# A change to a kernel

A Trainium2 kernel in Tile. Each change is traced through the code before it is run; then its result is given, and at the end why.

## The inputs

The reference program's inputs, by name, type and shape:

~~~text
x: float32 [8, 100, 512]
ctx_1024: float32 [8, 722, 512]
mask_BxS2_bk0: bool [8, 722]
g_xattn: float32 [2]
g_ffn: float32 [2]
L0_xattn_ln_x_g: float32 [512]
L0_xattn_ln_x_b: float32 [512]
L0_xattn_ln_l_g: float32 [512]
L0_xattn_ln_l_b: float32 [512]
L0_xattn_Wq: float32 [512, 1024]
L0_xattn_Wkv: float32 [512, 2048]
L0_xattn_Wout: float32 [1024, 512]
L0_xattn_ln_o_g: float32 [512]
L0_xattn_ln_o_b: float32 [512]
L0_ffn_router_w: float32 [512, 4]
L0_ffn_router_b: float32 [4]
L0_ffn_w1: float32 [4, 512, 2048]
L0_ffn_w3: float32 [4, 512, 2048]
L0_ffn_w2: float32 [4, 2048, 512]
L1_xattn_Wq: float32 [512, 512]
L1_xattn_bq: float32 [512]
L1_xattn_Wk: float32 [512, 512]
L1_xattn_bk: float32 [512]
L1_xattn_Wv: float32 [512, 512]
L1_xattn_bv: float32 [512]
L1_xattn_Wo: float32 [512, 512]
L1_xattn_bo: float32 [512]
L1_ffn_Wg: float32 [8, 512]
L1_ffn_W1: float32 [8, 1024, 512]
L1_ffn_W2: float32 [8, 1024, 512]
L1_ffn_W3: float32 [8, 512, 1024]
~~~

## The kernel

This version passes the check below. Parts that the changes do not touch are left out, as marked.

~~~python
from contextlib import ExitStack
import concourse.bass as bass
import concourse.tile as tile
from concourse import mybir
from concourse._compat import with_exitstack
from concourse.masks import make_identity
FP = mybir.dt.float32
U8 = mybir.dt.uint8
I32 = mybir.dt.int32
AF = mybir.ActivationFunctionType
ALU = mybir.AluOpType
AX = mybir.AxisListType
PSUM = bass.MemoryType.PSUM
P = 128
B = 8
S = 100
D = 512
KC = D // P
NT = B * S
HALF = NT // 2
CTX = 722
KEYS = CTX + S
KH = KEYS // 2
H0, D0 = 16, 64
IN0 = H0 * D0
H1, D1 = 16, 32
STRIDE = 16
M1 = CTX // STRIDE
E0, F0 = 4, 2048
E1, F1 = 8, 1024
FG = 512
EPS = 1e-5
# ... lines 33 to 42 stand in the diff
NKT = len(KT_)
V_XG, V_XB, V_LG, V_LB, V_BQ, V_BK = range(6)
R_OG, R_OB, R_BV, R_BO = range(4)
@with_exitstack
def flamingo_gated(
    ctx: ExitStack,
    tc: tile.TileContext,
    x: bass.AP,
    ctx_in: bass.AP,
    ctx_heads: bass.AP,
    mask: bass.AP,
    gates_in: bass.AP,
    vecs_p: bass.AP,
    vecs_r: bass.AP,
# ... lines 57 to 61 left out
    f0_w1: bass.AP,
    f0_w3: bass.AP,
    f0_w2: bass.AP,
# ... lines 65 to 69 left out
    f1_w1: bass.AP,
    f1_w2: bass.AP,
    f1_w3: bass.AP,
    out: bass.AP,
):
    nc = tc.nc
    const = ctx.enter_context(tc.tile_pool(name="const", bufs=1))
    state = ctx.enter_context(tc.tile_pool(name="state", bufs=1))
    small = ctx.enter_context(tc.tile_pool(name="small", bufs=4))
    dram = ctx.enter_context(tc.tile_pool(name="dram", bufs=1, space=bass.MemoryType.DRAM))
    ident = const.tile([P, P], FP, name="ident")
    make_identity(nc, ident)
    neg_half = const.tile([P, 8], FP, name="neg_half")
    nc.gpsimd.memset(neg_half, -0.5)
    m8 = const.tile([B, CTX], U8, name="m8")
    nc.scalar.dma_start(m8, mask)
    xs = []
    for b in range(B):
        xb = state.tile([S, D], FP, tag=f"x{b}", name=f"x{b}")
        nc.sync.dma_start(xb, x[b])
        xs.append(xb)
    vp = const.tile([P, 6, KC], FP, name="vp")
    nc.sync.dma_start(vp, vecs_p)
    gt = const.tile([P, 4], FP, name="gt")
# ... lines 94 to 96 left out
    t_ffn = [gt[:, 2:3], gt[:, 3:4]]
    def row(i, name, n=S, pool=const):
        t = pool.tile([n, D], FP, name=name)
        nc.sync.dma_start(t, vecs_r[i].partition_broadcast(n))
        return t
    bv = row(R_BV, "bv", M1)
    bo = row(R_BO, "bo")
    nc.vector.tensor_scalar_mul(bo, bo, t_attn[1][:S])
    rb = const.tile([S, E0], FP, name="rb")
    nc.sync.dma_start(rb, router_b.partition_broadcast(S))
    rw = const.tile([P, KC, E0], FP, name="rw")
    nc.sync.dma_start(rw, router_w.rearrange("(kc p) e -> p kc e", p=P))
    wg = const.tile([P, KC, E1], FP, name="wg")
    nc.sync.dma_start(wg, f1_wg.rearrange("(kc p) e -> p kc e", p=P))
    ones = const.tile([P, P], FP, name="ones")
    nc.gpsimd.memset(ones, 1.0)
    below = const.tile([P, P], FP, name="below")
    nc.gpsimd.affine_select(
# ... lines 115 to 150 stand in the diff
        for i in range(e):
            nc.gpsimd.memset(r[:, :, i : i + 1], float(e - i))
        ranks[e] = r
    def stats(src, n, mv, i):
        st = small.tile([P, 6], FP, tag="st", name="st", bufs=8)
        nc.vector.bn_stats(st[:n], src)
        nc.vector.bn_aggr(mv[:n, i, :], st[:n])
    def rstd(mv, n, i, k=1):
        v = mv[:n, i : i + k, 1:2]
        nc.gpsimd.tensor_scalar(v, v, EPS, None, ALU.add)
        nc.gpsimd.tensor_tensor(v, v, neg_half[:n, :k].unsqueeze(2), ALU.pow)
    def normalize(dst, src, mv, n, i):
        nc.vector.tensor_scalar(
            dst, src, mv[:n, i, 0:1], mv[:n, i, 1:2], ALU.subtract, ALU.mult
        )
    wpool = tc.alloc_tile_pool(name="a_w", bufs=1)
    wq = wpool.tile([P, KC, IN0], FP, name="wq")
    wkv = wpool.tile([P, KC, 2 * IN0], FP, name="wkv")
    wo = wpool.tile([P, IN0 // P, D], FP, name="wo")
# ... lines 170 to 180 left out
    nc.gpsimd.iota(
        places, pattern=[[1, FEW]], base=0, channel_multiplier=0,
        allow_small_or_imprecise_dtypes=True,
    )
    lane = wpool.tile([P, 1], FP, name="lane")
    nc.gpsimd.iota(
        lane, pattern=[[0, 1]], base=0, channel_multiplier=1,
        allow_small_or_imprecise_dtypes=True,
    )
    index = wpool.tile([P, B], I32, name="index")
    counts = wpool.tile([P, B], FP, name="counts")
    most = wpool.tile([1, 1], I32, name="most")
    with ExitStack() as ph:
        prep = ph.enter_context(tc.tile_pool(name="p_w", bufs=1))
        ps_c = ph.enter_context(tc.tile_pool(name="p_ps", bufs=2, space=PSUM))
# ... lines 196 to 199 left out
        nc.vector.tensor_tensor_scan(cum, cum, zero, 0.0, ALU.add, ALU.add)
        idx = prep.tile([P, B], FP, name="idx")
        for b in range(B):
            pc = ps_c.tile([P, 2, 512], FP, tag="c", name="pc")
            half = CTX // 2
            for hf in range(2):
                nc.tensor.matmul(
                    pc[:, hf, :half],
                    ident[:B, b : b + 1].to_broadcast([B, P]),
# ... lines 209 to 213 left out
            nc.vector.tensor_scalar(
                le, pc[:, :, :half], lane, None, ALU.is_le, ALU.add,
                accum_out=idx[:, b : b + 1],
            )
            nc.scalar.copy(counts[:, b : b + 1], pc[:, 1, half - 1 : half])
            nc.vector.tensor_scalar(
                index[:, b : b + 1], idx[:, b : b + 1], float(CTX - 1), float(b * CTX),
                ALU.min, ALU.add,
            )
        top = prep.tile([1, 1], FP, name="top")
        nc.vector.tensor_reduce(top, counts[:1, :], AX.X, ALU.max)
        nc.vector.tensor_copy(most, top)
    few = nc.values_load(most, min_val=0, max_val=CTX)
    def project_out(b, oT, ps_mm, work):
        py = ps_mm.tile([P, 512], FP, tag="mm", name="py")
        for c in range(IN0 // P):
            nc.tensor.matmul(
                py[:S],
# ... lines 232 to 236 left out
        mv = small.tile([P, 1, 2], FP, tag="mv", name="mv", bufs=6)
        stats(py[:S], S, mv, 0)
        rstd(mv, S, 0)
        y = work.tile([S, D], FP, tag="y", name=f"y{b}")
        normalize(y, py[:S], mv, S, 0)
        nc.gpsimd.tensor_tensor(y, y, og, ALU.mult)
        nc.gpsimd.tensor_tensor(y, y, ob, ALU.add)
        nc.gpsimd.tensor_tensor(xs[b], xs[b], y, ALU.add)
    def attend_to_all():
        ph = ExitStack()
        ld = ph.enter_context(tc.tile_pool(name="a_ld", bufs=3))
        kvp = ph.enter_context(tc.tile_pool(name="a_kv", bufs=1))
        work = ph.enter_context(tc.tile_pool(name="a_work", bufs=2))
        ps_mm = ph.enter_context(tc.tile_pool(name="a_mm", bufs=3, space=PSUM))
        ps_s = ph.enter_context(tc.tile_pool(name="a_s", bufs=1, space=PSUM))
        ps_t = ph.enter_context(tc.tile_pool(name="a_t", bufs=2, space=PSUM))
        ps_o = ph.enter_context(tc.tile_pool(name="a_o", bufs=1, space=PSUM))
        def prepare(b):
# ... lines 255 to 258 left out
            nc.gpsimd.tensor_scalar(bias[:, :CTX], m8, BIG, -BIG, ALU.mult, ALU.add)
            nc.gpsimd.memset(bias[:, CTX:], 0.0)
            for g0 in (0, 4):
                group = CT[g0 : g0 + 4]
                base = group[0][0]
                width = sum(n for _, n in group)
                xns = []
                for i, (t0, n) in enumerate(group):
                    ct = ld.tile([P, D], FP, tag="ct", name=f"ct{b}_{g0 + i}", bufs=6)
                    nc.sync.dma_start(ct[:n], ctx_in[b, t0 : t0 + n, :])
                    mv = small.tile([P, 1, 2], FP, tag="mv", name="mv", bufs=6)
                    stats(ct[:n], n, mv, 0)
                    rstd(mv, n, 0)
                    normalize(ct[:n], ct[:n], mv, n, 0)
                    xns.append(ct)
                for kc in range(KC):
                    pt = ps_mm.tile([P, 512], FP, tag="mm", name="pt_c")
                    for ct, (t0, n) in zip(xns, group):
                        nc.tensor.transpose(
                            pt[:, t0 - base : t0 - base + n],
                            ct[:n, bass.ts(kc, P)],
                            ident[:n, :n],
                        )
                    nc.scalar.activation(
                        kvT[:, kc, base : base + width],
                        pt[:, :width],
# ... lines 285 to 288 left out
            la = ld.tile([S, D], FP, tag="la", name=f"la{b}", bufs=1)
            mv = small.tile([P, 1, 2], FP, tag="mv", name="mv", bufs=6)
            stats(xs[b], S, mv, 0)
            rstd(mv, S, 0)
            normalize(la, xs[b], mv, S, 0)
            mv = small.tile([P, 1, 2], FP, tag="mv", name="mv", bufs=6)
            stats(la, S, mv, 0)
            rstd(mv, S, 0)
            normalize(la, la, mv, S, 0)
            pt = ps_mm.tile([P, 512], FP, tag="mm", name="pt_l")
            for kc in range(KC):
                nc.tensor.transpose(
                    pt[:, bass.ts(kc, S)], la[:, bass.ts(kc, P)], ident[:S, :S]
                )
            for kc in range(KC):
                nc.vector.tensor_scalar(
                    kvT[:, kc, CTX:],
                    pt[:, bass.ts(kc, S)],
                    vp[:, V_LG, kc : kc + 1],
                    vp[:, V_LB, kc : kc + 1],
                    ALU.mult,
                    ALU.add,
# ... lines 311 to 330 left out
        def project_k(b, kvT, c):
            kT = work.tile([P, KEYS], FP, tag="kT", name=f"kT{b}_{c}", bufs=3)
# ... lines 333 to 344 left out
        def project_v(b, kvT, hf):
            v = kvp.tile([P, NKT, 512], FP, tag="v", name=f"v{b}_{hf}", bufs=2)
            for t, (k0, n) in enumerate(KT_):
                pv = ps_mm.tile([P, 512], FP, tag="mm", name="pv")
                for kc in range(KC):
                    nc.tensor.matmul(
                        pv[:n],
                        kvT[:, kc, k0 : k0 + n],
                        wkv[:, kc, bass.ds(IN0 + hf * 512, 512)],
# ... lines 354 to 361 left out
        def softmax(h, qT, kT, bias, sums):
            r = slice((h % 2) * D0, (h % 2) * D0 + D0)
            ps = ps_s.tile([P, 2, 512], FP, tag="s", name="ps_s")
# ... lines 365 to 388 left out
        def weigh(h, pr, v, po):
            prT = work.tile([P, NKT, S], FP, tag="prT", name="prT")
            for t0, t1 in ((0, 4), (4, NKT)):
                pt = ps_t.tile([P, 512], FP, tag="t", name="ps_t")
# ... lines 393 to 415 left out
        def finish_half(b, hf, po, sums, oT):
# ... lines 417 to 425 left out
            pt = ps_t.tile([P, 512], FP, tag="t", name="ps_ot")
# ... lines 427 to 434 left out
        ready = prepare(0)
        for b in range(B):
# ... lines 437 to 441 left out
            for hf in range(2):
# ... lines 443 to 453 left out
                elif b + 1 < B:
                    ready = prepare(b + 1)
# ... lines 456 to 461 left out
    def attend_to_few(index, counts):
        ph = ExitStack()
        ld = ph.enter_context(tc.tile_pool(name="f_ld", bufs=2))
        kvp = ph.enter_context(tc.tile_pool(name="f_kv", bufs=2))
        work = ph.enter_context(tc.tile_pool(name="f_work", bufs=2))
        ps_mm = ph.enter_context(tc.tile_pool(name="f_mm", bufs=3, space=PSUM))
        ps_s = ph.enter_context(tc.tile_pool(name="f_s", bufs=1, space=PSUM))
        ps_t = ph.enter_context(tc.tile_pool(name="f_t", bufs=2, space=PSUM))
        ps_o = ph.enter_context(tc.tile_pool(name="f_o", bufs=1, space=PSUM))
        def gather(b):
            ct = ld.tile([P, D], FP, tag="ct", name=f"ct{b}", bufs=4)
            nc.gpsimd.indirect_dma_start(
                out=ct,
                out_offset=None,
                in_=ctx_in.rearrange("b t d -> (b t) d"),
                in_offset=bass.IndirectOffsetOnAxis(ap=index[:, b : b + 1], axis=0),
            )
            return ct
        class Pair:
# ... lines 481 to 496 left out
            def prepare(self, j):
# ... lines 498 to 500 left out
                nc.gpsimd.tensor_scalar(
                    bias[:, S:], places[:S, :FEW], counts[:S, b : b + 1], -BIG,
                    ALU.is_ge, ALU.mult,
# ... lines 504 to 506 left out
                mv = small.tile([P, 1, 2], FP, tag="mv", name="mv", bufs=6)
                stats(ct, P, mv, 0)
                rstd(mv, P, 0)
                normalize(ct, ct, mv, P, 0)
                la = ld.tile([S, D], FP, tag="la", name=f"la{b}")
                mv = small.tile([P, 1, 2], FP, tag="mv", name="mv", bufs=6)
                stats(xs[b], S, mv, 0)
                rstd(mv, S, 0)
                normalize(la, xs[b], mv, S, 0)
                mv = small.tile([P, 1, 2], FP, tag="mv", name="mv", bufs=6)
                stats(la, S, mv, 0)
                rstd(mv, S, 0)
                normalize(la, la, mv, S, 0)
# ... lines 520 to 522 left out
                ):
                    pt = ps_mm.tile([P, 512], FP, tag="mm", name="pt_f")
                    for kc in range(KC):
                        nc.tensor.transpose(
                            pt[:, bass.ts(kc, n)], src[:, bass.ts(kc, P)], ident[:n, :n]
                        )
                    for kc in range(KC):
                        nc.scalar.activation(
                            self.kvT[:, kc, j, k0 : k0 + n],
                            pt[:, bass.ts(kc, n)],
# ... lines 533 to 565 left out
            def values(self, j, t, hf):
                k0, n = ((0, S), (S, FEW))[t]
                pv = ps_mm.tile([P, 512], FP, tag="mm", name="pv_f")
                for kc in range(KC):
                    nc.tensor.matmul(
                        pv[:n],
                        self.kvT[:, kc, j, k0 : k0 + n],
                        wkv[:, kc, bass.ds(IN0 + hf * 512, 512)],
# ... lines 574 to 577 left out
        def softmax(p, j, c):
            ps = ps_s.tile([P, 2, 512], FP, tag="s", name="ps_sf")
            for r in range(2):
                rows = bass.ts(r, D0)
                nc.tensor.matmul(
                    ps[:S, r, :FK],
                    p.qT[rows, c, j, :],
                    p.kT[rows, c, j, :],
# ... lines 586 to 589 left out
            for r in range(2):
                pr = work.tile([S, FK], FP, tag="pr", name="pr_f", bufs=6)
                nmax = small.tile([S, 1], FP, tag="nmaxf", name="nmax", bufs=6)
                nc.vector.tensor_tensor_reduce(
                    out=pr,
                    in0=ps[:S, r, :FK],
# ... lines 596 to 598 left out
                    op0=ALU.add,
# ... lines 600 to 606 left out
                prs.append(pr)
            return p, j, c, prs
        def weigh(p, j, c, prs, po):
            pt = ps_t.tile([P, 512], FP, tag="t", name="ps_tf")
            for r in range(2):
                nc.tensor.transpose(pt[:S, bass.ts(r, S)], prs[r][:, :S], ident[:S, :S])
            for r in range(2):
                nc.tensor.transpose(pt[:, bass.ts(2 + r, S)], prs[r][:, S:], ident[:S, :S])
            prT = work.tile([P, 4, S], FP, tag="prT", name="prT_f")
            nc.vector.tensor_copy(
                prT[:S, :2, :].rearrange("p t s -> p (t s)"), pt[:S, : 2 * S]
            )
            nc.scalar.copy(
                prT[:, 2:, :].rearrange("p t s -> p (t s)"), pt[:, 2 * S : 4 * S]
            )
            for t, n in ((0, S), (1, FEW)):
                for r in range(2):
                    nc.tensor.matmul(
                        po[bass.ts(r, D0), bass.ts(c % 4, S)],
                        p.v[:n, j, t, bass.ds((2 * c + r) * D0, D0)],
# ... lines 627 to 634 left out
        for i in range(B // 2):
# ... lines 636 to 639 left out
            def finish(last):
                nonlocal po, oT
                p, j, c, _ = last
# ... lines 643 to 653 left out
                    project_out(p.bs[j], oT, ps_mm, work)
            for k, (j, c) in enumerate(todo):
                now = softmax(pair, j, c)
                until = len(fill) * (k + 1) // len(todo)
                for step in fill[done:until]:
                    step()
                done = until
                if last is not None:
                    finish(last)
                last = now
            finish(last)
            pair = following
        ph.close()
    with tc.If(few <= FEW) as short:
# ... lines 668 to 678 stand in the diff
        if len(src.shape) == 3:
            nc.sync.dma_start(t, src.rearrange("o (c p) n -> p (o c) n", p=P))
        else:
# ... lines 682 to 699 stand in the diff
                    pt[:, bass.ts(kc, S)], xn[:, bass.ts(kc, P)], ident[:S, :S]
                )
            nc.vector.tensor_copy(
                xT[:, :, bass.ts(b, S)],
# ... lines 704 to 711 stand in the diff
        for c in range(H1 // 4):
            pk = ps_pool.tile([P, 512], FP, tag="a", name="pk1")
            pvs = [
                ps_pool.tile([P, 512], FP, tag="b", name=f"pv1_{i}") for i in range(2)
            ]
            for r in range(4):
                h = 4 * c + r
                cols = bass.ts(h, D1)
                ch = wk_.tile([P, KC, B * M1], FP, tag="ch", name="ch")
                nc.sync.dma_start(ch, ctx_heads[h].rearrange("(k p) n -> p k n", p=P))
                for kc in range(KC):
                    nc.tensor.matmul(
                        pk[bass.ts(r, D1), : B * M1],
                        wk[:, kc, cols],
# ... lines 726 to 729 left out
                for b in range(B):
                    for kc in range(KC):
                        nc.tensor.matmul(
                            pvs[b // 4][:M1, bass.ds((b % 4) * 128 + r * D1, D1)],
                            ch[:, kc, bass.ts(b, M1)],
                            wv[:, kc, cols],
# ... lines 736 to 741 left out
            for i in range(2):
                nc.vector.tensor_tensor(
                    v1[:, 4 * i : 4 * i + 4, bass.ts(c, 128)],
                    pvs[i][:M1].rearrange("p (b n) -> p b n", b=4),
                    bv[:, bass.ts(c, 128)].unsqueeze(1).to_broadcast([M1, 4, 128]),
                    ALU.add,
                )
    def router(ps_pool, xT, w, e):
        pl = ps_pool.tile([P, 512], FP, tag="m", name="pl")
        for b in range(B):
            for kc in range(KC):
                nc.tensor.matmul(
                    pl[:S, bass.ts(b, e)],
                    xT[:, kc, bass.ts(b, S)],
# ... lines 756 to 759 left out
        lg = wk_.tile([S, B, e], FP, tag="lg", name="lg")
# ... lines 761 to 764 left out
    def over(t, e):
        return t.unsqueeze(2).to_broadcast([S, B, e])
    def top1(v, e, name):
        m = wk_.tile([S, B], FP, tag=f"{name}m", name=f"{name}m")
        nc.vector.tensor_reduce(m, v, AX.X, ALU.max)
        s = wk_.tile([S, B, e], FP, tag=f"{name}s", name=f"{name}s")
        nc.vector.tensor_tensor(s, v, over(m, e), ALU.is_equal)
        nc.vector.tensor_tensor(s, s, ranks[e], ALU.mult)
        r = wk_.tile([S, B], FP, tag=f"{name}r", name=f"{name}r")
        nc.vector.tensor_reduce(r, s, AX.X, ALU.max)
        nc.vector.tensor_tensor(s, ranks[e], over(r, e), ALU.is_equal)
        return m, s
    def top2(v, e):
        m1, s1 = top1(v, e, "p")
        rest = wk_.tile([S, B, e], FP, tag="rest", name="rest")
        nc.vector.scalar_tensor_tensor(rest, s1, -BIG, v, ALU.mult, ALU.add)
        m2, s2 = top1(rest, e, "q")
        return m1, s1, m2, s2
    def gates_0(ps_pool, xT):
        lg = router(ps_pool, xT, rw, E0)
        nc.vector.tensor_tensor(
            lg, lg, rb.unsqueeze(1).to_broadcast([S, B, E0]), ALU.add
        )
        m = wk_.tile([S, B], FP, tag="gm", name="gm")
        nc.vector.tensor_reduce(m, lg, AX.X, ALU.max)
        nc.vector.tensor_tensor(lg, lg, over(m, E0), ALU.subtract)
        nc.scalar.activation(lg, lg, AF.Exp)
        nc.vector.tensor_reduce(m, lg, AX.X, ALU.add)
        nc.vector.reciprocal(m, m)
        nc.vector.tensor_tensor(lg, lg, over(m, E0), ALU.mult)
        m1, s1, m2, s2 = top2(lg, E0)
        nc.vector.tensor_tensor(m, m1, m2, ALU.add)
        nc.vector.reciprocal(m, m)
        nc.vector.tensor_tensor(m1, m1, m, ALU.mult)
        nc.vector.tensor_tensor(m2, m2, m, ALU.mult)
        return m1, s1, m2, s2
    def gates_1(ps_pool, xT):
        lg = router(ps_pool, xT, wg, E1)
        m1, s1, m2, s2 = top2(lg, E1)
        nc.vector.tensor_tensor(m2, m2, m1, ALU.subtract)
        nc.scalar.activation(m2, m2, AF.Exp)
        nc.vector.tensor_scalar(m1, m2, 1.0, None, ALU.add)
# ... lines 807 to 818 stand in the diff
        )
        for k in range(1, B):
            nc.tensor.matmul(
                pp[:S, k * E : B * E],
                ones[:S, :S],
                sel[:, : B - k, :].rearrange(flat),
                start=False,
                stop=(k == B - 1),
                skip_group_check=True,
# ... lines 828 to 992 stand in the diff
        ps_m = ph.enter_context(tc.tile_pool(name="c_m", bufs=1, space=PSUM))
# ... lines 994 to 1000 stand in the diff
        for c in range(4):
            for hf in range(2):
                pq = ps_t.tile([P, 512], FP, tag="t", name="pq1")
                for kc in range(KC):
                    nc.tensor.matmul(
                        pq[:, :HALF],
                        wq[:, kc, bass.ts(c, P)],
                        xT[:, kc, bass.ts(hf, HALF)],
                        start=(kc == 0),
                        stop=(kc == KC - 1),
                    )
                nc.scalar.activation(
                    qT[:, c, bass.ts(hf, HALF)],
                    pq[:, :HALF],
# ... lines 1015 to 1017 left out
        def scores_1(b):
            ps = ps_s.tile([P, 4, 512], FP, tag="s", name="ps_s1")
            for c in range(4):
                for r in range(4):
                    nc.tensor.matmul(
                        ps[:S, r, bass.ts(c, M1)],
# ... lines 1024 to 1028 left out
            sv = ps[:S, :, : 4 * M1].rearrange("p r (c k) -> p r c k", c=4)
            mx = wk_.tile([S, 4, 4], FP, tag="mx", name="mx")
            nc.vector.tensor_reduce(mx, sv, AX.X, ALU.max)
            pr = wk_.tile([S, 4, 4, M1], FP, tag="pr1", name="pr1")
            nc.vector.tensor_tensor(
                pr, sv, mx.unsqueeze(3).to_broadcast([S, 4, 4, M1]), ALU.subtract
            )
            nc.scalar.activation(pr, pr, AF.Exp, scale=D1 ** -0.5)
            sm = wk_.tile([S, 4, 4], FP, tag="sm", name="sm")
            nc.vector.tensor_reduce(sm, pr, AX.X, ALU.add)
            nc.vector.reciprocal(sm, sm)
            return pr, sm
        def values_1(b, pr, sm):
            po = ps_o.tile([P, 512], FP, tag="o", name="po1")
            for r in range(4):
                pt = ps_t.tile([P, 512], FP, tag="t", name="ps_t1")
                for c in range(4):
                    nc.tensor.transpose(
                        pt[:M1, bass.ts(c, S)], pr[:, r, c, :], ident[:S, :S]
                    )
                prT = wk_.tile([M1, 4 * S], FP, tag="prT1", name="prT1")
                nc.scalar.copy(prT, pt[:M1, : 4 * S])
                for c in range(4):
                    cols = bass.ts(4 * c + r, D1)
                    nc.tensor.matmul(
                        po[:S, cols],
                        prT[:, bass.ts(c, S)],
                        v1[:, b, cols],
# ... lines 1057 to 1059 left out
            o = wk_.tile([S, D], FP, tag="o1", name="o1", bufs=1)
            nc.vector.tensor_tensor(
                o.rearrange("p (c r d) -> p r c d", c=4, r=4),
                po[:S].rearrange("p (c r d) -> p r c d", c=4, r=4),
                sm.unsqueeze(3).to_broadcast([S, 4, 4, D1]),
                ALU.mult,
            )
            pt = ps_t.tile([P, 512], FP, tag="t", name="ps_ot1")
            for c in range(4):
                nc.tensor.transpose(
                    pt[:, bass.ts(c, S)], o[:, bass.ts(c, P)], ident[:S, :S]
                )
            oT = wk_.tile([P, 4 * S], FP, tag="oT1", name="oT1", bufs=1)
            nc.scalar.copy(oT, pt[:, : 4 * S])
            py = ps_m.tile([P, 512], FP, tag="m", name="py1")
            for c in range(4):
                nc.tensor.matmul(
                    py[:S],
# ... lines 1078 to 1080 left out
                    stop=(c == 3),
                )
            y = wk_.tile([S, D], FP, tag="y1", name="y1")
            nc.vector.scalar_tensor_tensor(
                y, py[:S], t_attn[1][:S], bo, ALU.mult, ALU.add
            )
            nc.gpsimd.tensor_tensor(xs[b], xs[b], y, ALU.add)
        last = None
        for b in range(B):
            now = scores_1(b)
            if last is not None:
                values_1(b - 1, *last)
            last = now
        values_1(B - 1, *last)
# ... lines 1095 to 1106 stand in the diff
    from concourse.bass_utils import run_bass_kernel_spmd
    a = {k: np.asarray(v) for k, v in inputs.items()}
    def columns(*names):
        return np.stack([a[n].reshape(KC, P).T for n in names], axis=1)
    ctx_heads = (
        a["ctx_1024"][:, : M1 * STRIDE]
        .reshape(B, M1, STRIDE, D)
        .transpose(2, 3, 0, 1)
        .reshape(STRIDE, D, B * M1)
    )
    arrays = {
        "x": a["x"],
        "ctx": a["ctx_1024"],
        "ctx_heads": ctx_heads,
# ... lines 1121 to 1134 left out
        "f0_w1": a["L0_ffn_w1"],
        "f0_w3": a["L0_ffn_w3"],
        "f0_w2": a["L0_ffn_w2"],
        "wq1": a["L1_xattn_Wq"].T,
        "wk1": a["L1_xattn_Wk"].T,
        "wv1": a["L1_xattn_Wv"].T,
        "wo1": a["L1_xattn_Wo"].T,
        "f1_wg": a["L1_ffn_Wg"].T,
        "f1_w1": a["L1_ffn_W1"].transpose(0, 2, 1),
        "f1_w2": a["L1_ffn_W2"].transpose(0, 2, 1),
        "f1_w3": a["L1_ffn_W3"].transpose(0, 2, 1),
# ... lines 1146 to 1148 left out
    for name, v in arrays.items():
        v = np.ascontiguousarray(v)
        given[f"in_{name}_dram"] = v
        args.append(
            nc.dram_tensor(
# ... lines 1154 to 1156 left out
    args.append(nc.dram_tensor("out_dram", (B, S, D), FP, kind="ExternalOutput").ap())
# ... lines 1158 to 1161 left out
~~~

## The check

Each version is built for the chip and then run in the instruction-level simulator with its race detector on. The run must end, and the outputs must be finite and agree with the reference within bounds. A version can fail by a data race, a semaphore race, a deadlock, NaN or inf, wrong values, a read of memory that it has not written, or a refusal by the build. The simulator fills memory that was never written with NaN and refuses most reads of bytes that still belong to an earlier tile. Tile gives a tile its slot at its first write; tiles of one tag take their slots in the order in which the code first writes them, while other ready work may be reordered; a deadlock over slots is found when the kernel is built. The race detector takes semaphore waits and drains, with what follows from them, as order. Queue order serves between TensorE's matmuls and transposes, except in the row-tile case below; on another engine it does not order a compute instruction's write after an earlier compute instruction's read, whatever the distance. It also counts as data races, when nothing orders them, two engines on one PSUM bank and 32-partition quadrant, reads included; two matmuls from different row tiles of one tiling mode into one bank and quadrant; and two Pool instructions in which different Q7 cores both read or both write the same 16 partitions, the cores being counted from each operand's start partition. A wait on an engine's compute instruction covers its earlier compute instructions. Most reads of SBUF or PSUM bytes last written under another tensor's name are refused, padding included.

## Change 1, to the kernel above

~~~diff
--- before.py
+++ after.py
@@ -33,10 +33,9 @@
 BIG = 1e30
 FEW = P
 FK = S + FEW
-T0, T1 = 256, 128
-NS0 = (2 * NT + E0 * (T0 - 1)) // T0
-NS1 = (2 * NT + E1 * (T1 - 1)) // T1
-ROW = D + 2
+ET = (NT + P - 1) // P
+VISIT = 4
+STEP = 64
 FMAX = 3.4028234663852886e38
 CT = [(t * P, min(P, CTX - t * P)) for t in range((CTX + P - 1) // P)]
 KT_ = [(t * P, min(P, KEYS - t * P)) for t in range((KEYS + P - 1) // P)]
@@ -115,36 +114,32 @@
         below, ones, pattern=[[1, P]], compare_op=ALU.is_gt, fill=0.0, base=0,
         channel_multiplier=-1,
     )
-    numbers = const.tile([P, 32], FP, name="numbers")
+    lanes = const.tile([P, P], FP, name="lanes")
     nc.gpsimd.iota(
-        numbers, pattern=[[1, 32]], base=0, channel_multiplier=0,
+        lanes, pattern=[[1, P]], base=0, channel_multiplier=0,
         allow_small_or_imprecise_dtypes=True,
     )
     tokens = const.tile([P, B], FP, name="tokens")
     nc.gpsimd.iota(
-        tokens, pattern=[[S, B]], base=0, channel_multiplier=1,
+        tokens, pattern=[[S, B]], base=1, channel_multiplier=1,
         allow_small_or_imprecise_dtypes=True,
     )
-    xg0 = dram.tile([NS0 * T0, ROW], FP, name="xg0")
-    xg1 = dram.tile([NS1 * T1, ROW], FP, name="xg1")
-    xr = dram.tile([NT + max(T0, T1), D], FP, name="xr")
-    blank = const.tile([P, 2, ROW], FP, name="blank")
+    firsts = const.tile([S, E1], FP, name="firsts")
+    nc.gpsimd.iota(
+        firsts, pattern=[[ET * P, E1]], base=0, channel_multiplier=0,
+        allow_small_or_imprecise_dtypes=True,
+    )
+    spare = const.tile([P, 1], FP, name="spare")
+    nc.gpsimd.iota(
+        spare, pattern=[[0, 1]], base=NT + 1, channel_multiplier=1,
+        allow_small_or_imprecise_dtypes=True,
+    )
+    xnd = dram.tile([NT + P, D], FP, name="xnd")
+    xr = dram.tile([NT + P, D], FP, name="xr")
+    blank = const.tile([P, D], FP, name="blank")
     nc.vector.memset(blank, 0.0)
-    for t in range(2):
-        nc.gpsimd.iota(
-            blank[:, t, D + 1 : D + 2], pattern=[[0, 1]], base=NT + t * P,
-            channel_multiplier=1, allow_small_or_imprecise_dtypes=True,
-        )
-    def fill_blanks():
-        for xg, n, t in ((xg0, NS0, T0), (xg1, NS1, T1)):
-            for j in range(n):
-                nc.sync.dma_start(
-                    xg[bass.ts(j, t), :].rearrange("(t p) d -> p t d", p=P),
-                    blank[:, : t // P, :],
-                )
-        nc.sync.dma_start(
-            xr[NT:, :].rearrange("(t p) d -> p t d", p=P), blank[:, :, :D]
-        )
+    nc.gpsimd.dma_start(xnd[NT:, :], blank)
+    nc.gpsimd.dma_start(xr[NT:, :], blank)
     ranks = {}
     for e in (E0, E1):
         r = const.tile([S, B, e], FP, name=f"rank{e}")
@@ -668,11 +663,8 @@
         attend_to_few(index, counts)
     with short.Else():
         attend_to_all()
-    fill_blanks()
     wpool.release()
     wts = ctx.enter_context(tc.tile_pool(name="wts", bufs=2))
-    hid = ctx.enter_context(tc.tile_pool(name="hid", bufs=3))
-    xlp = ctx.enter_context(tc.tile_pool(name="xlp", bufs=1))
     kv1 = ctx.enter_context(tc.tile_pool(name="kv1", bufs=1))
     def weight(tag, src, bufs=2):
         t = wts.tile([P, 4, 512], FP, tag=tag, name=tag, bufs=bufs)
@@ -682,18 +674,14 @@
             nc.sync.dma_start(t, src.rearrange("(c p) n -> p c n", p=P))
         return t
     def norm_transposed(ps_pool, keep=False):
-        xT = xlp.tile([P, KC, NT], FP, tag="xT", name="xT")
+        xT = wk_.tile([P, KC, NT], FP, tag="xT", name="xT", bufs=1)
         mv = wk_.tile([P, B, 2], FP, tag="mvx", name="mvx")
-        xns = []
         for b in range(B):
             stats(xs[b], S, mv, b)
         rstd(mv, S, 0, B)
         for b in range(B):
-            xn = wk_.tile([S, ROW], FP, tag="xn", name="xn", bufs=B + 1)
-            xns.append(xn)
-            normalize(xn[:, :D], xs[b], mv, S, b)
-            if keep:
-                nc.gpsimd.tensor_copy(xn[:, D + 1 : D + 2], tokens[:S, b : b + 1])
+            xn = wk_.tile([S, D], FP, tag="xn", name="xn", bufs=4)
+            normalize(xn, xs[b], mv, S, b)
             pt = ps_pool.tile([P, 512], FP, tag="m", name="pt_x")
             for kc in range(KC):
                 nc.tensor.transpose(
@@ -704,8 +692,9 @@
                 pt[:, : KC * S].rearrange("p (k s) -> p k s", s=S),
             )
             if keep:
+                nc.scalar.dma_start(xnd[bass.ts(b, S), :], xn)
                 nc.scalar.dma_start(xr[bass.ts(b, S), :], xs[b])
-        return xT, xns
+        return xT
     def keys_values_1(ps_pool, k1T, v1):
         wk = weight("w1", wk1, bufs=3)
         wv = weight("w3", wv1, bufs=3)
@@ -807,12 +796,13 @@
         nc.vector.reciprocal(m1, m1)
         nc.vector.tensor_tensor(m2, m2, m1, ALU.mult)
         return m1, s1, m2, s2
-    def dispatch(ps_pool, E, T, NS, xg, xns, m1, s1, m2, s2, t_gate):
+    def dispatch(ps_pool, E, m1, s1, m2, s2, t_gate):
         flat = "p b e -> p (b e)"
+        n = E * ET
         sel = wk_.tile([S, B, E], FP, tag="sel", name="sel")
         nc.vector.tensor_tensor(sel, s1, s2, ALU.add)
         pp = ps_pool.tile([P, 512], FP, tag="m", name="pp")
-        before, total = pp[:S, : B * E], pp[:, B * E : B * E + E]
+        before, total = pp[:S, : B * E], pp[:1, B * E : B * E + E]
         nc.tensor.matmul(
             before, below[:S, :S], sel.rearrange(flat), start=True, stop=False,
             skip_group_check=True,
@@ -828,165 +818,204 @@
             )
         for b in range(B):
             nc.tensor.matmul(
-                total, ones[:S, :], sel[:, b, :], start=(b == 0), stop=(b == B - 1),
+                total, ones[:S, :1], sel[:, b, :], start=(b == 0), stop=(b == B - 1),
                 skip_group_check=True,
             )
-        most = (NT + T - 1) // T
-        tot = wk_.tile([P, E], FP, tag="tot", name="tot")
-        nc.vector.tensor_scalar(tot, total, 1.0 / T, None, ALU.mult)
-        cmp = wk_.tile([P, E, most], FP, tag="cmp", name="cmp")
-        nc.vector.tensor_tensor(
-            cmp,
-            tot.unsqueeze(2).to_broadcast([P, E, most]),
-            numbers[:, :most].unsqueeze(1).to_broadcast([P, E, most]),
-            ALU.is_gt,
-        )
-        used = wk_.tile([P, E], FP, tag="used", name="used")
-        nc.vector.tensor_reduce(used, cmp, AX.X, ALU.add)
-        ends = wk_.tile([P, E], FP, tag="ends", name="ends")
-        nc.vector.tensor_copy(ends[:, 0:1], used[:, 0:1])
-        for e in range(1, E):
-            nc.vector.tensor_tensor(
-                ends[:, e : e + 1], ends[:, e - 1 : e], used[:, e : e + 1], ALU.add
-            )
-        first = wk_.tile([P, E], FP, tag="first", name="first")
-        nc.vector.tensor_tensor(first, ends, used, ALU.subtract)
-        nc.vector.tensor_scalar(first, first, float(T), None, ALU.mult)
-        of = wk_.tile([1, NS, E], FP, tag="of", name="of")
-        nc.vector.tensor_tensor(
-            of,
-            numbers[0:1, :NS].unsqueeze(2).to_broadcast([1, NS, E]),
-            ends[0:1].unsqueeze(1).to_broadcast([1, NS, E]),
-            ALU.is_ge,
-        )
-        plan = wk_.tile([1, NS + 1], FP, tag="plan", name="plan")
-        nc.vector.tensor_reduce(plan[:, :NS], of, AX.X, ALU.add)
-        nc.vector.tensor_scalar(
-            plan[:, :NS], plan[:, :NS], float(E - 1), None, ALU.min
-        )
-        nc.vector.tensor_copy(plan[:, NS : NS + 1], ends[0:1, E - 1 : E])
-        plan_i = wk_.tile([1, NS + 1], I32, tag="plan_i", name="plan_i")
-        nc.vector.tensor_copy(plan_i, plan)
         row_ = wk_.tile([S, B, E], FP, tag="row_", name="row_")
         nc.vector.tensor_tensor(
             row_,
             pp[:S, : B * E].rearrange("p (b e) -> p b e", e=E),
-            first[:S].unsqueeze(1).to_broadcast([S, B, E]),
+            firsts[:, :E].unsqueeze(1).to_broadcast([S, B, E]),
             ALU.add,
         )
-        for g, s in ((m1, s1), (m2, s2)):
-            nc.vector.tensor_scalar_mul(g, g, t_gate[:S])
+        r = wk_.tile([S, 2, B], FP, tag="r", name="r")
+        g = wk_.tile([S, 2, B], FP, tag="g", name="g")
+        for i, (m, s) in enumerate(((m1, s1), (m2, s2))):
+            nc.vector.tensor_scalar_mul(g[:, i], m, t_gate[:S])
             nc.vector.tensor_tensor(s, s, row_, ALU.mult)
-            r = wk_.tile([S, B], FP, tag="r", name="r")
-            nc.vector.tensor_reduce(r, s, AX.X, ALU.add)
-            ri = wk_.tile([S, B], I32, tag="ri", name="ri")
-            nc.vector.tensor_copy(ri, r)
-            for b in range(B):
-                xn = xns[b]
-                if g is m2:
-                    xn = wk_.tile([S, ROW], FP, tag="xn2", name="xn2")
-                    nc.gpsimd.tensor_copy(xn, xns[b])
-                nc.gpsimd.tensor_copy(xn[:, D : D + 1], g[:, b : b + 1])
+            nc.vector.tensor_reduce(r[:, i], s, AX.X, ALU.add)
+        ri = wk_.tile([S, 2, B], I32, tag="ri", name="ri")
+        nc.vector.tensor_copy(ri, r)
+        nc.vector.tensor_scalar(ri, ri, 7, None, ALU.logical_shift_right)
+        hi = wk_.tile([S, 2, B], FP, tag="hi", name="hi")
+        nc.vector.tensor_copy(hi, ri)
+        lo = wk_.tile([S, 2, B], FP, tag="lo", name="lo")
+        nc.vector.scalar_tensor_tensor(lo, hi, -float(P), r, ALU.mult, ALU.add)
+        place = wk_.tile([S, 2 * B, P], FP, tag="place", name="place", bufs=1)
+        of = wk_.tile([S, 2 * B, 2, n], FP, tag="of", name="of", bufs=1)
+        def wide(t, n):
+            return t.rearrange("p c b -> p (c b)").unsqueeze(2).to_broadcast([S, 2 * B, n])
+        nc.vector.tensor_tensor(
+            place, wide(lo, P),
+            lanes[:S].unsqueeze(1).to_broadcast([S, 2 * B, P]), ALU.is_equal,
+        )
+        nc.vector.tensor_tensor(
+            of[:, :, 0], wide(hi, n),
+            lanes[:S, :n].unsqueeze(1).to_broadcast([S, 2 * B, n]), ALU.is_equal,
+        )
+        nc.vector.tensor_tensor(of[:, :, 1], of[:, :, 0], wide(g, n), ALU.mult)
+        for i in range(2):
+            t = of[:, bass.ts(i, B), 0]
+            nc.gpsimd.tensor_tensor(
+                t, t, tokens[:S].unsqueeze(2).to_broadcast([S, B, n]), ALU.mult
+            )
+        pe = ps_pool.tile([P, 512], FP, tag="m", name="pe")
+        for k in range(2 * B):
+            nc.tensor.matmul(
+                pe[:, : 2 * n],
+                place[:, k],
+                of[:, k].rearrange("p i n -> p (i n)"),
+                start=(k == 0),
+                stop=(k == 2 * B - 1),
+            )
+        gate = kv1.tile([P, n], FP, tag="gate", name="gate")
+        nc.vector.tensor_copy(gate, pe[:, n : 2 * n])
+        rows = kv1.tile([P, n], I32, tag="rows", name="rows")
+        free = wk_.tile([P, n], FP, tag="free", name="free")
+        nc.vector.tensor_scalar(free, pe[:, :n], 0.0, spare, ALU.is_equal, ALU.mult)
+        nc.vector.scalar_tensor_tensor(rows, pe[:, :n], -1.0, free, ALU.add, ALU.add)
+        cnt = kv1.tile([1, E], I32, tag="cnt", name="cnt")
+        nc.vector.tensor_copy(cnt, total)
+        return rows, gate, cnt
+    def experts(E, F, rows, gate, cnt, wa, wb, wc):
+        ph = ExitStack()
+        hid = ph.enter_context(tc.tile_pool(name="e_hid", bufs=2))
+        wk_ = ph.enter_context(tc.tile_pool(name="e_wk", bufs=2))
+        ps = ph.enter_context(tc.tile_pool(name="e_ps", bufs=1, space=PSUM))
+        counts = [
+            nc.values_load(cnt[0:1, e : e + 1], min_val=0, max_val=NT) for e in range(E)
+        ]
+        def fetch(e, t0, n):
+            xts = []
+            for t in range(n):
+                xt = wk_.tile([P, D], FP, tag="xt", name="xt", bufs=7)
+                k = e * ET + t0 + t
                 nc.gpsimd.indirect_dma_start(
-                    out=xg,
-                    out_offset=bass.IndirectOffsetOnAxis(ap=ri[:, b : b + 1], axis=0),
-                    in_=xn,
-                    in_offset=None,
-                )
-        return plan_i
-    def experts(ps_pool, E, F, T, NS, xg, plan, wa, wb, wc):
-        nt = T // P
-        least = (2 * NT + T - 1) // T
-        def slot(j):
-            e = nc.sync.value_load(plan[0:1, j : j + 1], min_val=0, max_val=E - 1)
-            xt = wk_.tile([P, nt, ROW], FP, tag="xt", name="xt")
-            nc.scalar.dma_start(
-                xt, xg[bass.ts(j, T), :].rearrange("(t p) d -> p t d", p=P)
-            )
-            xT = wk_.tile([P, KC, T], FP, tag="xTs", name="xTs")
-            for t in range(nt):
-                pt = ps_pool.tile([P, 512], FP, tag="m", name="pt_s")
+                    out=xt,
+                    out_offset=None,
+                    in_=xnd,
+                    in_offset=bass.IndirectOffsetOnAxis(ap=rows[:, k : k + 1], axis=0),
+                )
+                xts.append(xt)
+            return xts, wk_.tile(
+                [P, KC, n * P], FP, tag=f"xT{n}", name=f"xT{n}", bufs=2 if n == VISIT else 1
+            )
+        def transposed(xts, xT):
+            for t, xt in enumerate(xts):
+                pt = ps.tile([P, 512], FP, tag="m", name="pt_s", bufs=2)
                 for kc in range(KC):
                     nc.tensor.transpose(
-                        pt[:, bass.ts(kc, P)], xt[:, t, bass.ts(kc, P)], ident
+                        pt[:, bass.ts(kc, P)], xt[:, bass.ts(kc, P)], ident
                     )
                 nc.vector.tensor_copy(
-                    xT[:, :, bass.ts(t, P)],
-                    pt.rearrange("p (k s) -> p k s", s=P),
-                )
-            to = wk_.tile([P, nt], I32, tag="to", name="to", bufs=3)
-            nc.vector.tensor_copy(to, xt[:, :, D + 1])
-            pys = [
-                ps_pool.tile([P, 512], FP, tag="y", name="py_e") for _ in range(nt)
-            ]
+                    xT[:, :, bass.ts(t, P)], pt.rearrange("p (k s) -> p k s", s=P)
+                )
+        def group(e, fg, first="", bufs=3):
+            cols = bass.ts(fg, FG)
+            return (
+                weight(first + "w1", wa[e, :, cols], bufs=bufs),
+                weight(first + "w3", wb[e, :, cols], bufs=bufs),
+                weight(first + "w2", wc[e, cols, :], bufs=bufs),
+            )
+        def visit(e, t0, T, xT, first, before_last):
+            if T == 0:
+                before_last()
+                return
+            cuts = [(t, min(P, T - t)) for t in range(0, T, P)]
+            pys = [ps.tile([P, 512], FP, tag="y", name="py_e", bufs=4) for _ in cuts]
+            pas = [ps.tile([P, 512], FP, tag="a", name="pa")]
+            pbs = [ps.tile([P, 512], FP, tag="b", name="pb")]
+            if T <= 2 * P:
+                pas.append(ps.tile([P, 512], FP, tag="y", name="pa2", bufs=4))
+                pbs.append(ps.tile([P, 512], FP, tag="y", name="pb2", bufs=4))
             def down(fg, hT, w2):
-                for t in range(nt):
-                    for j_ in range(FG // P):
+                for (c, n), py in zip(cuts, pys):
+                    for j in range(FG // P):
                         nc.tensor.matmul(
-                            pys[t],
-                            hT[:, j_, bass.ts(t, P)],
-                            w2[:, j_, :],
-                            start=(fg == 0 and j_ == 0),
-                            stop=(fg == F // FG - 1 and j_ == FG // P - 1),
+                            py[:n],
+                            hT[:, j, c : c + n],
+                            w2[:, j, :],
+                            start=(fg == 0 and j == 0),
+                            stop=(fg == F // FG - 1 and j == FG // P - 1),
                         )
             last = None
             for fg in range(F // FG):
-                cols = bass.ts(fg, FG)
-                pick = bass.ds(e, 1)
-                w1 = weight("w1", wa[pick, :, cols], bufs=3)
-                w3 = weight("w3", wb[pick, :, cols], bufs=3)
-                w2 = weight("w2", wc[pick, cols, :], bufs=3)
-                hT = hid.tile([P, FG // P, T], FP, tag="hT", name="hT")
-                for j_ in range(FG // P):
-                    pa = ps_pool.tile([P, 512], FP, tag="a", name="pa")
-                    pb = ps_pool.tile([P, 512], FP, tag="b", name="pb")
+                w1, w3, w2 = first if first and fg == 0 else group(e, fg)
+                hT = hid.tile([P, FG // P, VISIT * P], FP, tag="hT", name="hT")
+                for j in range(FG // P):
+                    pa, pb = pas[j % len(pas)], pbs[j % len(pbs)]
                     for w, p in ((w1, pa), (w3, pb)):
                         for kc in range(KC):
                             nc.tensor.matmul(
                                 p[:, :T],
-                                w[:, kc, bass.ts(j_, P)],
-                                xT[:, kc, :],
+                                w[:, kc, bass.ts(j, P)],
+                                xT[:, kc, :T],
                                 start=(kc == 0),
                                 stop=(kc == KC - 1),
                             )
-                    sg = wk_.tile([P, T], FP, tag="sg", name="sg")
-                    nc.scalar.activation(sg, pa[:, :T], AF.Sigmoid)
-                    nc.vector.tensor_tensor(sg, sg, pa[:, :T], ALU.mult)
-                    nc.vector.tensor_tensor(hT[:, j_, :], sg, pb[:, :T], ALU.mult)
+                    sg = wk_.tile([P, VISIT * P], FP, tag="sg", name="sg")
+                    nc.scalar.activation(sg[:, :T], pa[:, :T], AF.Sigmoid)
+                    nc.vector.tensor_tensor(sg[:, :T], sg[:, :T], pa[:, :T], ALU.mult)
+                    nc.vector.tensor_tensor(hT[:, j, :T], sg[:, :T], pb[:, :T], ALU.mult)
                 if last is not None:
                     down(*last)
                 last = (fg, hT, w2)
+            before_last()
             down(*last)
-            for t in range(nt):
+            for i, ((c, n), py) in enumerate(zip(cuts, pys)):
+                k = e * ET + t0 + i
                 y = wk_.tile([P, D], FP, tag="ye", name="ye")
-                nc.vector.tensor_scalar_mul(y, pys[t], xt[:, t, D : D + 1])
+                nc.vector.tensor_scalar_mul(y[:n], py[:n], gate[:n, k : k + 1])
                 nc.gpsimd.indirect_dma_start(
                     out=xr,
-                    out_offset=bass.IndirectOffsetOnAxis(ap=to[:, t : t + 1], axis=0),
-                    in_=y,
+                    out_offset=bass.IndirectOffsetOnAxis(ap=rows[:n, k : k + 1], axis=0),
+                    in_=y[:n],
                     in_offset=None,
                     compute_op=ALU.add,
                 )
-        n = nc.values_load(plan[0:1, NS : NS + 1], min_val=least, max_val=NS)
-        for j in range(least):
-            slot(j)
-        def further(j):
-            if j < NS:
-                with tc.If(n > j):
-                    slot(j)
-                    further(j + 1)
-        further(least)
+        def by_count(count, lo, hi, do):
+            if lo == hi:
+                do(lo)
+                return
+            mid = (lo + hi) // 2
+            with tc.If(count > mid * STEP) as more:
+                by_count(count, mid + 1, hi, do)
+            with more.Else():
+                by_count(count, lo, mid, do)
+        whole = VISIT * P // STEP
+        most = (NT + STEP - 1) // STEP
+        early = group(0, 0, "first_", 1)
+        now = fetch(0, 0, VISIT)
+        transposed(*now)
+        for e in range(E):
+            xT = now[1]
+            first = early if e == 0 else None
+            now = fetch(e + 1, 0, VISIT) if e + 1 < E else None
+            def ready(now=now):
+                if now is not None:
+                    transposed(*now)
+            with tc.If(counts[e] > VISIT * P) as many:
+                rest = fetch(e, VISIT, ET - VISIT)
+                visit(e, 0, VISIT * P, xT, first, lambda: transposed(*rest))
+                by_count(
+                    counts[e], whole + 1, most,
+                    lambda k: visit(e, VISIT, (k - whole) * STEP, rest[1], None, ready),
+                )
+            with many.Else():
+                by_count(
+                    counts[e], 0, whole, lambda k: visit(e, 0, k * STEP, xT, first, ready)
+                )
+        ph.close()
     k1T = kv1.tile([P, H1 // 4, B * M1], FP, name="k1T")
     v1 = kv1.tile([M1, B, D], FP, name="v1")
     with ExitStack() as ph:
         wk_ = ph.enter_context(tc.tile_pool(name="b_wk", bufs=2))
         ps = ph.enter_context(tc.tile_pool(name="b_ps", bufs=2, space=PSUM))
         keys_values_1(ps, k1T, v1)
-        xT, xns = norm_transposed(ps, keep=True)
-        plan = dispatch(ps, E0, T0, NS0, xg0, xns, *gates_0(ps, xT), t_ffn[0])
-        experts(ps, E0, F0, T0, NS0, xg0, plan, f0_w1, f0_w3, f0_w2)
-        for b in range(B):
-            nc.sync.dma_start(xs[b], xr[bass.ts(b, S), :])
+        plan = dispatch(ps, E0, *gates_0(ps, norm_transposed(ps, keep=True)), t_ffn[0])
+    experts(E0, F0, *plan, f0_w1, f0_w3, f0_w2)
+    for b in range(B):
+        nc.sync.dma_start(xs[b], xr[bass.ts(b, S), :])
     with ExitStack() as ph:
         att = ph.enter_context(tc.tile_pool(name="c_att", bufs=1))
         wk_ = ph.enter_context(tc.tile_pool(name="c_wk", bufs=2))
@@ -994,7 +1023,7 @@
         ps_s = ph.enter_context(tc.tile_pool(name="c_s", bufs=1, space=PSUM))
         ps_t = ph.enter_context(tc.tile_pool(name="c_t", bufs=2, space=PSUM))
         ps_o = ph.enter_context(tc.tile_pool(name="c_o", bufs=1, space=PSUM))
-        xT, _ = norm_transposed(ps_m)
+        xT = norm_transposed(ps_m)
         wq = weight("w1", wq1, bufs=3)
         wo = weight("w3", wo1, bufs=3)
         qT = att.tile([P, 4, NT], FP, name="q1T")
@@ -1095,12 +1124,11 @@
     with ExitStack() as ph:
         wk_ = ph.enter_context(tc.tile_pool(name="d_wk", bufs=2))
         ps = ph.enter_context(tc.tile_pool(name="d_ps", bufs=2, space=PSUM))
-        xT, xns = norm_transposed(ps, keep=True)
-        plan = dispatch(ps, E1, T1, NS1, xg1, xns, *gates_1(ps, xT), t_ffn[1])
-        experts(ps, E1, F1, T1, NS1, xg1, plan, f1_w1, f1_w2, f1_w3)
-        for b in range(B):
-            eng = nc.sync if b % 2 else nc.scalar
-            eng.dma_start(out[b], xr[bass.ts(b, S), :])
+        plan = dispatch(ps, E1, *gates_1(ps, norm_transposed(ps, keep=True)), t_ffn[1])
+    experts(E1, F1, *plan, f1_w1, f1_w2, f1_w3)
+    for b in range(B):
+        eng = nc.sync if b % 2 else nc.scalar
+        eng.dma_start(out[b], xr[bass.ts(b, S), :])
 def kernel(**inputs):
     import numpy as np
     import concourse.bacc as bacc
~~~

### Trace

1. The diff, in order.
   - Constants: `ET = 7`, `VISIT = 4`, `STEP = 64` replace the slot constants.
   - Const tiles: `lanes`, `firsts`, `spare`, a smaller `blank`, `tokens` from base 1. DRAM tiles `xnd` and `xr` have 928 rows, and two Pool-queue DMAs fill the rows from NT on.
   - `fill_blanks()` and pools `hid` and `xlp` go.
   - `norm_transposed`: `xT` moves to `wk_`, `xn` has 4 slots, and `xnd` and `xr` are stored.
   - `dispatch`: a one-hot matmul into `pe` builds `rows` and `gate` in `kv1`; `cnt`, also in `kv1`, is copied from `total`.
   - `experts`: own pools, gathers, trees of `tc.If` on counts, `first_` weight tags.
   - Callers: experts run after the `wk_` block closes.

2. Blank rows. `nc.gpsimd.dma_start(xnd[NT:, :], blank)` writes rows 800..927 of `xnd`, and the next line does the same for `xr`. Both follow the memset of `blank`, which Tile tracks. The stores `xnd[bass.ts(b, S), :]` cover 0..799 (b=0: 0..99, b=3: 300..399, b=7: 700..799). Every row that a gather can name has a writer.

3. Positions. Is the row index right? `before` is the count of earlier tokens for the expert, and `firsts` adds 896·e. For e=3, position 130: r = 2818, hi = 22, lo = 2; hi = 3·7+1. The largest is e=7, position 799: r = 7071, hi = 55 < n = 56, lo = 31. The fp32 values are below 2^24, so exact. `lo` is hi·(−128) + r, exact too.
   - The shift `tensor_scalar(ri, ri, 7, None, ALU.logical_shift_right)` is on int32 in and out. The Trainium skill, in its page on DVE scalar operands, says logical shifts work exactly on the raw lane and that immediates there are raw bits, so an integer 7 is the fitting form. Its encoding by the builder is the one thing not printed.

4. `pe`. `place[:, k]` is [100,128] stationary, `of[:, k]` is [100, 2n], 112 columns at most, one bank. Each (lane, column) has at most one contributor over 16 matmuls, so the sum is token+1 or 0. `of[:, :, 1]` is computed from the unscaled one-hot before Pool multiplies `of[:, :, 0]`; Tile orders that write after the read. The two Pool writes touch different bytes and neither reads the other's half.
   - `free` is (pe==0)·(801+p); `rows` = pe − 1 + free. Filled: token 0..799. Empty: 800+p, at most 927, unique per lane. No index is repeated within a scatter: an expert gets each token once, since top1 and top2 choose different experts.

5. Bank `pp`. `total` is now one partition; its `start=True` clears quadrant 0's bits in a bank holding `before`. Does `before` lose data? The PSUM page of the Trainium skill says only bits are cleared, and the `before` group ends with k = 7 earlier. `pp` and `pe` share tag "m" with two slots, so `cnt` may read `total` after `pe` is written. No loss.

6. Counts. Tree Else: k 0..8, T = 0..512. Tree in `many`: k 9..13, T = 64..320. Count 400: k=7, T=448, cuts 128,128,128,64. Count 800: first visit 512, then T=320, cuts 128,128,64 against 3 fetched tiles. Count 0: `before_last()` is still called. Each leaf calls `ready` exactly once, so the next `xT4` is written on every path. Every filled lane is below T; lanes between count and T hold gate 0 and spare rows.

7. PSUM in `experts`: m 2, y 4, a 1, b 1 make 8 banks, and the earlier pools are closed. Does tag y run out? T = 512: 4 `pys`. T = 320: 3, no extras. T = 256: 2 `pys` plus `pa2`, `pb2` make 4. T = 64: 1+2. `pa2` is first written at j=1, before `pys` in `down`, yet all fit in four slots, so no visit waits on itself.

8. Slots of `xt`: at e the four for e+1 are fetched before the `If`; the current four were transposed earlier. `rest` adds 3, giving 7 with bufs=7. `xT4` holds current and next, bufs=2; `xT3` one. Weights: `w1` for fg, `w2` of fg−1 kept, bufs 3. `first_` has one slot, freed by e=0's readers before layer two loads it. No cycle is found.

9. SBUF during `experts`, in bytes. wts: 9·8192 + 3·8192 = 98304. state 16384. Printed const: ident, ones, below, lanes 2048; m8 736; bv, bo, blank 6144; ranks 384; small ones about 480: 9792. kv1: 5760+16384+480 = 22624. hid 16384. e_wk: 14336+16384+6144+4096+4096 = 45056. Sum 208544 of about 212,800. About 4,300 remain for `small`, whose printed tags take 256+192+192, and for tiles in left-out lines. `og` and `ob` have no printed allocation; `row` takes a `pool` argument, so their pool cannot be read off. It fits on the printed lines, with little margin.

10. Partial reads. `hT[:, j, :T]` is written and `hT[:, j, c:c+n]` read with c+n ≤ T. `sg`, `pa`, `pb` are cut to T. `y[:n]` is written before the scatter of `y[:n]`. `gate` and `rows` are written whole, in both layers, before being read. Nothing unwritten is read.

11. DRAM order. Is one scatter-add open to loss against the next? The DMA page of the Trainium skill says an accumulate needs the earlier DMA's semaphore; all scatters name the tile `xr`, so Tile tracks write after write and adds that wait. The reloads `nc.sync.dma_start(xs[b], xr[...])` read the same tile. Gathers read only `xnd`, which layer two rewrites after them by tracked dependency.

12. Weighing. No certain fault emerges. Remaining doubts are the integer shift, the narrow SBUF margin, eight live count values under nested conditionals, and tiles first written inside branches. The riskiest new access is the scatter `rows[:n, k : k + 1]` into `xr`; `nc.vector.scalar_tensor_tensor(rows, pe[:, :n], -1.0, free, ALU.add, ALU.add)` closes it by keeping each index unique and under 928. The forecast is a pass, with a build refusal the next likeliest.

Verdict before the run: it passes the check (chance of passing: 72 in 100).

### Result

The version passed the check. It also gave the right result on a Trainium2 chip.

## Why change 1 passed

A near version deadlocked:

~~~text
DeadlockException: Deadlock detected!
Tile w1_11340 (needed by I-11284, BassTileConditionalBlock from kernel.py::980) is waiting for a slot of tag 'w1' (without tag= or offset=, a tile's tag is its name) of pool 'wts' (bufs=3); only 2 of that tag's slots are held (by w1_10919, w1_11278), but this control-flow block can't start until as many are free as its body uses.
If the tiles on a line above must be live at the same time, raise bufs= for their tag or give some of them another tag.
  line 1185, in kernel: with tile.TileContext(nc) as tc:
~~~

From that version to this one (the hunks that bear on the fault; 3 others are left out):

~~~diff
--- before.py
+++ after.py
@@ -910,10 +911,10 @@
                     xT[:, :, bass.ts(t, P)], pt.rearrange("p (k s) -> p k s", s=P)
                 )
-        def group(e, fg):
+        def group(e, fg, first="", bufs=3):
             cols = bass.ts(fg, FG)
             return (
-                weight("w1", wa[e, :, cols], bufs=3),
-                weight("w3", wb[e, :, cols], bufs=3),
-                weight("w2", wc[e, cols, :], bufs=3),
+                weight(first + "w1", wa[e, :, cols], bufs=bufs),
+                weight(first + "w3", wb[e, :, cols], bufs=bufs),
+                weight(first + "w2", wc[e, cols, :], bufs=bufs),
             )
         def visit(e, t0, T, xT, first, before_last):
@@ -940,5 +941,5 @@
             last = None
             for fg in range(F // FG):
-                w1, w3, w2 = group(e, fg) if fg else first
+                w1, w3, w2 = first if first and fg == 0 else group(e, fg)
                 hT = hid.tile([P, FG // P, VISIT * P], FP, tag="hT", name="hT")
                 for j in range(FG // P):
@@ -984,9 +985,10 @@
         whole = VISIT * P // STEP
         most = (NT + STEP - 1) // STEP
+        early = group(0, 0, "first_", 1)
         now = fetch(0, 0, VISIT)
         transposed(*now)
         for e in range(E):
             xT = now[1]
-            first = group(e, 0)
+            first = early if e == 0 else None
             now = fetch(e + 1, 0, VISIT) if e + 1 < E else None
             def ready(now=now):
@@ -996,8 +998,7 @@
                 rest = fetch(e, VISIT, ET - VISIT)
                 visit(e, 0, VISIT * P, xT, first, lambda: transposed(*rest))
-                again = group(e, 0)
                 by_count(
                     counts[e], whole + 1, most,
-                    lambda k: visit(e, VISIT, (k - whole) * STEP, rest[1], again, ready),
+                    lambda k: visit(e, VISIT, (k - whole) * STEP, rest[1], None, ready),
                 )
             with many.Else():
~~~

The easiest place to break is slot supply for the expert weights at the nested `tc.If` blocks. Tags `w1`, `w3` and `w2` have three slots each, and every leaf of `by_count` with T above 0 calls `group(e, fg)` for up to `F0 // FG` = 4 groups. The rule comes from the message: a control-flow block "can't start until as many are free as its body uses". A weight loaded before a block and held for readers outside it, as in the other branch of an enclosing `If`, therefore occupies a slot which that block counts on.

The near version loaded `first = group(e, 0)` before the outer `If` and `again = group(e, 0)` before the inner `by_count`, both on those three-slot tags. The message shows two `w1` slots held, by `w1_10919` and `w1_11278` (likely `first` and `again`), and one free. The inner leaf loads `w1` for fg 1 to 3, so the block waits on a tile, likely `first`, whose last readers are in the outer `many.Else()` branch.

Here `again` is gone. The only preload, `early = group(0, 0, "first_", 1)`, has tags of its own. `w1, w3, w2 = first if first and fg == 0 else group(e, fg)` takes every other group inside the block that reads it. No `w1`, `w3` or `w2` tile crosses a block entry, so the slots can become free before it starts.

The trace in hindsight. Step 8 is where the real risk was met. It names the three-slot weight tags and the separate `first_` slot and reports "No cycle is found", but it never asks what a conditional block needs free at entry, so that reason is incomplete. Step 12 named the scatter into `xr` as the riskiest access instead.

Recounted: r = 2818 and 7071, eight PSUM banks, 208544 bytes with about 4,300 left; all hold.

The pass settles the build's acceptance of the integer shift, the SBUF margin, and the eight counts under nested conditionals; the chip run also gave right values. Branch counts that the inputs did not select are not run. Step 9 rested partly on left-out lines, as it says.

To carry over. When tile loads are placed around nested `tc.If` blocks, list for each tag the tiles allocated before a block and not used inside it but still read after it or in the other branch of an enclosing `If`, and check that the remaining slots cover what the block's body uses, counted up to `bufs`.
